# A change to a kernel

A Trainium2 kernel in raw Bass. Each change is traced through the code before it is run; then its result is given, and at the end why.

## The inputs

From the reference program:

~~~python
kernel_name = 'mk_gnn_ffn_d2_gnn_r8_7b97f5'
~~~

The reference program's inputs, by name, type and shape:

~~~text
x: float32 [1250, 512]
src: int32 [41250]
dst: int32 [41250]
edge_type_32: int32 [41250]
edge_weight1: float32 [41250, 1]
L0_gnn_bases: float32 [8, 512, 512]
L0_gnn_w_comp: float32 [32, 8]
L0_gnn_h_bias: float32 [512]
L0_ffn_w_gating: float32 [512, 16]
L0_ffn_w1: float32 [16, 512, 256]
L0_ffn_w2: float32 [16, 256, 512]
L1_gnn_wc: float32 [512, 512]
L1_gnn_wn: float32 [512, 512]
L1_gnn_bias: float32 [512]
L1_ffn_expert_weights: float32 [512, 2]
L1_ffn_expert_indices: int32 [512, 2]
L1_ffn_w1: float32 [8, 512, 256]
L1_ffn_w2: float32 [8, 256, 512]
~~~

## The kernel

This version passes the check below. Parts that the changes do not touch are left out, as marked.

~~~python
import concourse.bass as bass
from concourse import mybir
from contextlib import ExitStack
P = 128
N = 1250
F = 512
NF = F // P
NT = -(-N // P)
LAST = N - (NT - 1) * P
NP = NT * P
HALF = NT // 2
E = 41250
NREL, NBASE = 32, 8
# ... lines 14 to 16 left out
T1, EX1, TOPK, H1 = 512, 8, 2, 256
TT1 = T1 // P
EPS = 1e-5
BCH = 6
NB = -(-E // (P * BCH))
NCH = NB * BCH
TCOL = NCH + BCH
WIN = 8
W = -(-N // WIN) * WIN + WIN
PITCH = 8
ROWS = 108
RT = NCH // ROWS
THIRD = NCH // 3
CSTEP = 9
GRP = 3
WINN = 16
NGRP = BCH // GRP
PARTS = 3
NPITCH = 4
N_AHEAD = 6
N_PER = 4
EXC = EX0 - 4
# ... lines 39 to 44 stand in the diff
i32 = mybir.dt.int32
ALU = mybir.AluOpType
ACT = mybir.ActivationFunctionType
AX = mybir.AxisListType
ds = bass.ds
assert N_AHEAD + N_PER * EXC == NB and EXC % 2 == 0 and N_PER == 4 and N_AHEAD % 2 == 0
TURN = [0, 4, 8, 14, 3 * NT]
TBANK = [1, 4, 5]
TILE_AT = [6, 12, 17, 23, 28, 34, 39, 45, 50, NB]
SLOTS_ON = 3
SLOTW = P + WIN
SLOT = NF * NBASE * SLOTW
REACH = 2 * P
FAR = 4096.0
STEP, NSTEP, FW = 249, 5, REACH + WIN
def low_tile(n):
    return sum(s <= n for s in TILE_AT)
def begin(t):
    return BCH * TILE_AT[t] + 2 if t < NT - 1 else NCH
def base_at(t, k):
    return begin(t) + k * (begin(t + 1) - begin(t)) // NBASE
BESIDE = {base_at(t_, k_): (t_, k_) for t_ in range(NT - 1) for k_ in range(NBASE)}
# ... lines 67 to 70 left out
def rows(t):
    return P if t < NT - 1 else LAST
def cols(t):
    return min(P, W - t * P)
def build(nc, x, src_cols, dst_cols, wgt_cols, etype, dst_rows, bases, w_comp, h_bias, w_gating, f0_w1, f0_w2,
          wc, wn, g1_bias, x_weights, x_indices, f1_w1, f1_w2, out):
    xs_d = nc.dram_tensor("xs_d", (N, PARTS * F), bf16).ap()
# ... lines 78 to 80 left out
    with ExitStack() as ctx:
# ... lines 82 to 95 left out
        XG = BCH * PARTS * F // 2
        MID = XG + TCOL * PARTS * NBASE // 2
        with nc.sbuf_tensor("mid", [P, MID], f32) as mid:
# ... lines 99 to 102 left out
        def b(at, n):
            return big[:, at:at + n]
        ring = b(0, SLOTS_ON * SLOT + SLOT // 16)
        bases_s = [b(13056 + 2048 * k if k < 4 else 28000 + 2048 * (k - 4), 2048).rearrange("p (k f) -> p k f", k=NF) for k in range(NBASE)]
        def slot(t):
            return b((t % SLOTS_ON) * SLOT, SLOT)
        def slot3(t):
            return slot(t).rearrange("p (q w) -> p q w", w=SLOTW)
# ... lines 111 to 113 left out
        xin = [xin9[:, t] for t in range(NT - 1)] + [b(38368, F)]
        xs = b(13056, PARTS * NT * F // 2).bitcast(bf16).rearrange("p (t s f) -> p t s f", s=PARTS, f=F)
        onet = [b(at, EP // 2).bitcast(bf16) for at in (20736, 22880, 24608)]
        wgt = b(26336, TCOL)
# ... lines 118 to 124 left out
        dst_i = b(10624, TCOL).bitcast(i32)
        iota_i = b(10954, P).bitcast(i32)
        inv = b(22464, NCH)
        gaps = b(38880, NCH)
        lo_n, lo_at, up_at = b(39204, NCH), b(39528, NCH), b(39852, NCH)
        reach = b(27530, NCH)
        top3 = b(39852, NCH // GRP)
        zrow = b(21248, F)
# ... lines 133 to 139 left out
        away, base_v, col_v, col_w, fresh = [b(8704 + NCH * k, NCH) for k in range(5)]
        xg = mid[:, 0:XG].bitcast(bf16).rearrange("p (j s f) -> p j s f", j=BCH, s=PARTS)
        coef = mid[:, XG:XG + TCOL * PARTS * NBASE // 2].bitcast(bf16).rearrange("p (s c b) -> p s c b", s=PARTS, b=NBASE)
        cb = sb("cb", [P, 2, PARTS, BCH, NBASE, WIN], bf16)
        oh = sb("oh", [P, 2, BCH, WIN], bf16)
        rel = sb("rel", [P, TCOL])
        basef = sb("basef", [P, TCOL])
        basei = sb("basei", [1, NB * PITCH], i32)
        src_i = sb("src_i", [P, NCH + 2 * BCH], i32)
        dstf = sb("dstf", [P, TCOL])
# ... lines 150 to 160 left out
        wc4 = sb("wc4", [P, NBASE])
        wpart = sb("wpart", [P, PARTS, NBASE], bf16)
        qmask = sb("qmask", [P, 4])
        wbd = sb("wbd", [P, PARTS, 4, NBASE], bf16)
# ... lines 165 to 191 left out
        nT = big[:, 10240:10240 + UH * W].rearrange("p (u w) -> p u w", w=W)
        adj = big[:, 22880:22880 + NT * NP].rearrange("p (t u) -> p t u", u=NP)
        y2 = big[:, 35680:35680 + 6 * F].rearrange("p (j f) -> p j f", f=F)
        xh3 = big[:, 5120:10240].rearrange("p (t f) -> p t f", f=F)
        xT3 = big[:, 10240:11264].rearrange("p (s k n) -> p s k n", s=2, k=NF)
        beta_s = big[:, 15360:20480].rearrange("p (t f) -> p t f", f=F)
        ulo, uhi, reln = basef, dstf, rel
        base3 = sb("base3", [P, NB * NGRP])
        base3i = basei[:, 0:NB * NPITCH]
        wcs = m(0, 2048).rearrange("p (k f) -> p k f", k=NF)
        wns = m(2048, 2048).rearrange("p (k f) -> p k f", k=NF)
        cnt = sb("cnt", [P, UH])
        rcnt = sb("rcnt", [P, UH])
        w1s = [m(4096 + 2048 * s, 1024) for s in range(2)]
        w2s = [m(5120 + 2048 * s, 1024) for s in range(2)]
        xh4 = big[:, 5120:5120 + TT1 * F].rearrange("p (t f) -> p t f", f=F)
        hT1 = big[:, 12288:12288 + 4 * T1].rearrange("p (s k n) -> p s k n", s=2, k=2)
        ei = sb("ei", [P, TT1, TOPK], i32)
        ew = sb("ew", [P, TT1, TOPK])
        ef = big[:, 11300:11300 + TT1 * TOPK].rearrange("p (t k) -> p t k", k=TOPK)
        comb = big[:, 11400:11400 + TT1 * EX1].rearrange("p (t e) -> p t e", e=EX1)
# ... lines 213 to 219 stand in the diff
        exp_req exp_done mask_ready places slots_ready zrow_ready xe_zero slot_set x1_in
        xe_in0 xe_in1 xe_tp xe_out w1_in0 w1_in1 w2_in0 w2_in1 up relu down y_out y_st0 y_st1 y2_used
        n_zero n_oh n_c n_mm n_acc n_round n_ready tr tr_outa tr_outv xh3_ready alpha alpha_out beta beta_out wc_in wn_in gbias_in tp3 tp3_out
        gm g_out x4_ready tp4 tp4_high tp4_out w_high0 w_high1 w_low0 w_low1 h_high h_low up1 gelu down1 y1_used moe_in out_st dve""".split()
        S = {n: sem(n) for n in names}
        x_in = [sem(f"x_in{k}") for k in range(4)]
        et_in = [sem(f"etype_in{k}") for k in range(3)]
        base_in = [sem(f"base_in{k}") for k in range(NBASE)]
        g = [sem(f"gather{j}") for j in range(BCH)]
        gy = [sem(f"gather_out{j}") for j in range(6)]
        block = ctx.enter_context(nc.Block())
        def window_rounds(eng, k):
            eng.wait_ge(S["rounds_ready"], 1)
            return eng.value_load(rounds_i[0:1, k:k + 1], min_val=k, max_val=W // WIN)
        @block.sync
        def _(sp):
            sp.dma_start(dstr_i[0:ROWS, :, :], dst_rows.rearrange("(t p) e -> p t e", p=ROWS)).then_inc(S["rows_in"], 16)
            for k in range(3):
                sp.dma_start(xin9[:, 3 * k:3 * k + 3, :], x[3 * k * P:(3 * k + 3) * P, :].rearrange("(t p) f -> p t f", p=P)).then_inc(x_in[k], 16)
            sp.dma_start(xin[NT - 1][0:LAST, :], x[(NT - 1) * P:N, :]).then_inc(x_in[3], 16)
# ... lines 240 to 247 stand in the diff
                if n < NBASE:
                    sp.dma_start(bases_s[n], bases[n].rearrange("(k p) f -> p k f", p=P)).then_inc(base_in[n], 16)
                if n == 2:
                    sp.dma_start(hb[:], h_bias.to_broadcast([P, F])).then_inc(S["hb_in"], 16)
                    sp.dma_start(wg[:, :, :], w_gating.rearrange("(k p) e -> p k e", p=P)).then_inc(S["gate_in"], 16)
                    sp.dma_start(x1_d[N:NP, :], zrow[0:NP - N, :]).then_inc(S["xe_zero"], 16)
                if n >= Z_FROM:
                    z = n - Z_FROM
                    sp.dma_start(xe_d[z * ST:(z + 1) * ST, :], zrow[0:ST, :]).then_inc(S["xe_zero"], 16)
                for t in range(NT):
                    if n == min(TILE_AT[t] + 1, NB - 1):
                        if t >= 2:
                            sp.wait_ge(S["xt_used"], t - 1)
                        sp.dma_start(xt[0:rows(t), t % 2, :], x[t * P:t * P + rows(t), :]).then_inc(S[f"xt_in{t % 2}"], 16)
            sp.wait_ge(S["rows_done"], 1)
            for e in range(2):
                sp.dma_start(w1r[e], f0_w1[e].rearrange("(k p) h -> p k h", p=P)).then_inc(S[f"w1_in{e}"], 16)
                sp.dma_start(w2r[e], f0_w2[e].rearrange("(k p) f -> p k f", p=P)).then_inc(S[f"w2_in{e}"], 16)
            sp.wait_ge(S["tile_out0"], 16 * HALF)
            sp.wait_ge(S["tile_out1"], 16 * HALF)
            sp.dma_start(x1[:, 0:NT - 1, :], x1_d[0:(NT - 1) * P, :].rearrange("(t p) f -> p t f", p=P)).then_inc(S["x1_in"], 16)
            sp.dma_start(x1[0:LAST, NT - 1, :], x1_d[(NT - 1) * P:N, :]).then_inc(S["x1_in"], 16)
# ... lines 270 to 290 left out
            for e in range(EX1):
# ... lines 292 to 298 left out
                if e == 1:
                    sp.wait_ge(S["g_out"], NT)
                    sp.dma_start(out[T1:(NT - 1) * P, :].rearrange("(t p) f -> p t f", p=P), x1[:, TT1:NT - 1, :]).then_inc(S["out_st"], 16)
                    sp.dma_start(out[(NT - 1) * P:N, :], x1[0:LAST, NT - 1, :]).then_inc(S["out_st"], 16)
            for t in range(TT1):
                sp.wait_ge(S["y1_used"], TT1 * (EX1 - 1) + t + 1)
                sp.dma_start(out[t * P:(t + 1) * P, :], x1[:, t, :]).then_inc(S["out_st"], 16)
            sp.wait_ge(S["out_st"], 16 * (2 + TT1))
        @block.gpsimd
        def _(pool):
            nc.gpsimd.iota(iota_i[:], pattern=[[1, P]], base=0, channel_multiplier=0).then_inc(S["consts"], 1)
            nc.gpsimd.iota(part_i[:, 0:1], pattern=[[1, 1]], base=0, channel_multiplier=1).then_inc(S["consts"], 1)
            pool.dma_start(src_i[:, 0:NCH], src_cols[:, 0:NCH]).then_inc(S["src_in"], 16)
            pool.dma_start(src_i[:, NCH:NCH + 2 * BCH], src_cols[:, 0:2 * BCH]).then_inc(S["src_in"], 16)
            pool.dma_start(dst_i[:], dst_cols).then_inc(S["edges_in"], 16)
            pool.dma_start(wgt[:], wgt_cols).then_inc(S["edges_in"], 16)
            for k in range(NT):
                ch = slice(BCH * (TILE_AT[k - 1] if k else 0), BCH * TILE_AT[k])
                nc.gpsimd.memset(lo_n[:, ch], float(k * P))
                nc.gpsimd.memset(lo_at[0:1, ch], float((k % SLOTS_ON) * SLOT))
                nc.gpsimd.memset(up_at[0:1, ch], float(((k + 1) % SLOTS_ON - k % SLOTS_ON) * SLOT - P))
                near = ch.start + (BCH if k else 0)
                if k:
# ... lines 322 to 331 stand in the diff
                    pool.wait_ge(S["mm_done"], n * BCH + j + 1)
                    pool.nop(nofuse=True)
                    pool.indirect_dma_start(xg[:, j].rearrange("p s f -> p (s f)"), None, xs_d,
                                            bass.IndirectOffsetOnAxis(idx[:, h, j:j + 1], 0)).then_inc(g[j], 16)
            with pool.Fori(0, NB // 2) as i:
                for h in range(2):
                    gathers(i * 2 + h, h)
            extra = window_rounds(pool, 0)
            with pool.If(extra > 0):
                pool.wait_ge(S["tile_out0"], 16 * HALF)
                pool.wait_ge(S["tile_out1"], 16 * HALF)
                with pool.Fori(0, extra) as r:
                    with pool.Fori(0, NSTEP) as w:
                        with pool.Fori(0, NB // 2) as i:
                            for h in range(2):
                                gathers(r * (NSTEP * NB) + w * NB + i * 2 + h + NB, h)
                        for u in range(2):
                            pool.dma_start(xt[:, u, :], x1_d[ds(w * STEP + u * P, P), :]).then_inc(S["x_rows"], 16)
                        pool.wait_ge(S["x_added"], r * (2 * NSTEP) + w * 2 + 2)
                        pool.nop(nofuse=True)
                        for u in range(2):
                            pool.dma_start(x1_d[ds(w * STEP + u * P, P), :], xo[:, u, :]).then_inc(S["x_stored"], 16)
                        pool.wait_ge(S["x_stored"], r * (32 * NSTEP) + w * 32 + 32)
                for t in range(NT):
                    if t >= 2:
                        pool.wait_ge(S["re_ready"], t - 1)
                    pool.dma_start(xt[0:rows(t), t % 2, :], x1_d[t * P:t * P + rows(t), :]).then_inc(S[f"re_in{t % 2}"], 16)
            pool.end_ifs()
            pool.wait_ge(S["xe_zero"], 16 * (ZPART + 1))
            for k in range(2):
                pool.wait_ge(S["slots_ready"], k + 1)
                for t in range(NT):
                    pool.indirect_dma_start(xe_d, bass.IndirectOffsetOnAxis(slot_i[0:rows(t), k, t:t + 1], 0), xh2[0:rows(t), t, :], None,
                                            bounds_check=SLOTS - 1, oob_is_err=False).then_inc(S["slot_set"], 16)
            def expert_rows(e, h):
                pool.dma_start(xer[:, ds(3 * h, 3), :], xe_d[ds(e * CAP, CAP), :].rearrange("(s p) f -> p s f", p=ST)).then_inc(S[f"xe_in{h}"], 16)
            pool.wait_ge(S["slot_set"], 16 * 2 * NT)
            for e in range(2):
                expert_rows(e, e)
            with pool.Fori(1, EX0 // 2) as i:
                for h in range(2):
                    pool.wait_ge(S["xe_tp"], 6 * i + 3 * h - 3)
                    expert_rows(i * 2 + h, h)
            pool.wait_ge(S["y_st0"], 16 * EX0 // 2)
            pool.wait_ge(S["y_st1"], 16 * EX0 // 2)
            pool.wait_ge(S["up"], EX0)
            for n in range(2 * NT):
                if n >= 6:
                    pool.wait_ge(S["y2_used"], n - 5)
                pool.indirect_dma_start(y2[:, n % 6, :], None, ye_d, bass.IndirectOffsetOnAxis(slot_i[:, 2 + n % 2, n // 2:n // 2 + 1], 0)).then_inc(gy[n % 6], 16)
        @block.scalar
        def _(act):
            roots = [0]
            def root(a, b):
                roots[0] += 1
                act.wait_ge(S["std_req"], roots[0])
# ... lines 388 to 419 stand in the diff
            def coef_middle(k):
                act.wait_ge(S["coef_r"], k + 1)
# ... lines 422 to 431 stand in the diff
            def tile_columns(t):
                act.wait_ge(S["tp"], t + 1)
                if t >= 2:
                    act.wait_ge(S["logits"], t - 1)
                nc.scalar.copy(xT[:, t % 2, :, 0:rows(t)], ps[7][:].rearrange("p (k n) -> p k n", k=NF)[:, :, 0:rows(t)]).then_inc(S["tp_out"], 1)
            def tile_logits(t):
                act.wait_ge(S["logits"], t + 1)
                nc.scalar.copy(lgs[:, t, :], ps[7][:, 0:EX0]).then_inc(S["lg_out"], 1)
            def tile_stored(t):
                root(t, t + 1)
                if t + SLOTS_ON < NT:
                    act.wait_ge(S["folded"], t + 1)
                    nc.scalar.memzero(slot(t)).then_inc(S["slot_zero"], 1)
                act.wait_ge(S["xt_used"], t + 1)
                act.dma_start(x1_d[t * P:t * P + rows(t), :], xo[0:rows(t), t % 2, :]).then_inc(S[f"tile_out{t % 2}"], 16)
            for n in range(NB):
                for t in range(NT - 1):
# ... lines 449 to 454 stand in the diff
                    coef_middle(n // 2)
                for t in range(NT - 2):
                    if n == rows_at(t) // BCH + 1:
                        tile_columns(t)
                        tile_logits(t)
            tile_columns(NT - 2)
            tile_logits(NT - 2)
            tile_stored(NT - 1)
            tile_columns(NT - 1)
            tile_logits(NT - 1)
            extra = window_rounds(act, 0)
            with act.If(extra > 0):
                with act.Fori(0, extra) as r:
                    with act.Fori(0, NSTEP) as w:
                        with act.Fori(0, NB // 2) as i:
                            for h in range(2):
                                next_rows(r * (NSTEP * NB) + w * NB + i * 2 + h + NB, h, i * (2 * BCH) + (h + 2) * BCH)
                for t in range(NT):
                    act.wait_ge(S["re_req"], t + 1)
                    nc.scalar.activation(std[:, t:t + 1], mv[:, t:t + 1, 1], ACT.Sqrt, bias=eps[:]).then_inc(S["re_done"], 1)
                    act.wait_ge(S["re_tp"], t + 1)
                    nc.scalar.copy(xT[:, t % 2, :, 0:rows(t)], ps[7][:].rearrange("p (k n) -> p k n", k=NF)[:, :, 0:rows(t)]).then_inc(S["re_tp_out"], 1)
# ... lines 477 to 482 left out
            nc.scalar.memzero(big[:, 10240:10240 + UH * W]).then_inc(S["n_zero"], 1)
# ... lines 484 to 499 left out
            act.wait_ge(S["tile_out0"], 16 * HALF)
            act.wait_ge(S["tile_out1"], 16 * HALF)
# ... lines 502 to 528 left out
            def own_columns(t):
# ... lines 530 to 532 left out
                nc.scalar.copy(xT3[:, t % 2, :, 0:rows(t)], ps[t % 2][:].rearrange("p (k n) -> p k n", k=NF)[:, :, 0:rows(t)]).then_inc(S["tp3_out"], 1)
            def neighbour_out(t):
                act.wait_ge(S["beta"], t + 1)
                nc.scalar.copy(beta_s[0:rows(t), t, :], ps[6 + t % 2][0:rows(t), :]).then_inc(S["beta_out"], 1)
            for t in range(NT):
                root(t, t + 1)
# ... lines 539 to 556 left out
            root(0, TT1)
# ... lines 558 to 576 left out
        def _(pe):
# ... lines 578 to 585 left out
            pe.wait_ge(S["wbd_ready"], 1)
            def coefficients(k):
                pe.wait_ge(S["onet_ready"], k + 1)
                for u in range(3):
                    n = 3 * k + u
                    if n >= 2:
                        pe.wait_ge(S["coef_out"], n - 1)
                    for j in range(CSTEP):
                        for s in range(PARTS):
                            ins = MM(ps[6 + n % 2][:, j * 32:(j + 1) * 32], onet[k][:, (u * CSTEP + j) * P:(u * CSTEP + j + 1) * P],
                                     wbd[:, s].rearrange("p q b -> p (q b)"), start=s == 0, stop=s == PARTS - 1)
                    ins.then_inc(S["coef_mm"], 1)
            def products(n, h, j, built):
# ... lines 599 to 602 left out
                for f in range(NF):
                    for s in range(PARTS):
                        for c in range(PARTS - s):
                            ins = MM(ps[j][:, f * 64:(f + 1) * 64], xg[:, j, s, f * P:(f + 1) * P],
                                     cb[:, h, c, j].rearrange("p b w -> p (b w)"),
                                     start=s + c == 0, stop=s == PARTS - 1)
                ins.then_inc(S["mm_done"], 1)
            def tile_product(t, base):
                bank = ps[6] if t < NT - 1 else ps[0]
                if base == 0:
# ... lines 613 to 617 left out
                    if t == 0:
                        pe.wait_ge(S["coef_out"], 9)
                if t == 0:
                    pe.wait_ge(base_in[base], 16)
                for k in range(NF):
                    ins = MM(bank[0:rows(t), :], slot3(t)[:, k * NBASE + base, 0:rows(t)], bases_s[base][:, k, :],
# ... lines 624 to 626 left out
            def transpose_tile(t):
# ... lines 628 to 630 left out
                for k in range(NF):
                    ins = nc.tensor.transpose(ps[7][:, k * P:k * P + rows(t)], xh2[0:rows(t), t, k * P:(k + 1) * P], ident[0:rows(t), 0:rows(t)])
# ... lines 633 to 640 left out
            coefficients(0)
            for n in range(NB):
# ... lines 643 to 652 left out
                if n in (0, 2):
                    coefficients(n // 2 + 1)
# ... lines 655 to 663 left out
            with pe.If(extra > 0):
# ... lines 665 to 678 left out
                for t in range(NT):
# ... lines 680 to 682 left out
                    for k in range(NF):
                        ins = nc.tensor.transpose(ps[7][:, k * P:k * P + rows(t)], xh2[0:rows(t), t, k * P:(k + 1) * P], ident[0:rows(t), 0:rows(t)])
# ... lines 685 to 789 left out
            def neighbour_product(t):
# ... lines 791 to 793 left out
                for k in range(NF):
                    ins = MM(ps[6 + t % 2][0:rows(t), :], xT3[:, t % 2, k, 0:rows(t)], wns[:, k, :], start=k == 0, stop=k == NF - 1)
                ins.then_inc(S["beta"], 1)
            def own_product(t):
                if t >= 2:
                    pe.wait_ge(S["alpha_out"], t - 1)
                for k in range(NF):
                    ins = MM(ps[2 + t % 2][0:rows(t), :], xT3[:, t % 2, k, 0:rows(t)], wcs[:, k, :], start=k == 0, stop=k == NF - 1)
                ins.then_inc(S["alpha"], 1)
            for t in range(NT):
# ... lines 804 to 806 left out
                for k in range(NF):
                    ins = nc.tensor.transpose(ps[t % 2][:, k * P:k * P + rows(t)], xh3[0:rows(t), t, k * P:(k + 1) * P], ident[0:rows(t), 0:rows(t)])
# ... lines 809 to 818 left out
            for t in range(NT):
                if t >= 6:
                    pe.wait_ge(S["g_out"], t - 5)
                for u in range(NT):
                    ins = MM(ps[t % 6][0:rows(t), :], adj[0:rows(u), u, t * P:t * P + rows(t)], beta_s[0:rows(u), u, :], start=u == 0, stop=u == NT - 1)
# ... lines 824 to 861 left out
        def _(dve):
            V = nc.vector
            chain = [0]
            def link(ins):
                chain[0] += 1
                ins.then_inc(S["dve"], 1)
                dve.wait_ge(S["dve"], chain[0])
            roots = [0]
            def moments(t, src):
                link(V.bn_stats(stats[0:rows(t), :], src))
                link(V.bn_aggr(mv[0:rows(t), t, :], stats[0:rows(t), :]))
            def inverse_std(a, b):
                roots[0] += 1
                V.engine_nop().then_inc(S["std_req"], 1)
                dve.wait_ge(S["std_done"], roots[0])
                link(V.reciprocal(rstd[:, a:b], std[:, a:b]))
            def normalize(t, dst, src):
                return V.tensor_scalar(dst, src, mv[0:rows(t), t, 0:1], rstd[0:rows(t), t:t + 1], ALU.subtract, ALU.mult)
# ... lines 880 to 883 left out
            dve.wait_ge(S["consts"], 2)
# ... lines 885 to 887 left out
            V.tensor_copy(part[:], part_i[:]).then_inc(S["part_ready"], 1)
            dve.wait_ge(S["part_ready"], 1)
# ... lines 890 to 893 left out
            link(V.tensor_copy(dstr[0:ROWS], dstr_i[0:ROWS]))
            link(V.scalar_tensor_tensor(out=dstm[0:ROWS], in0=dstr[0:ROWS], scalar=float(N), in1=dstr[0:ROWS], op0=ALU.is_lt, op1=ALU.mult))
            link(V.tensor_reduce(mins[:, 0, :], dstr[0:ROWS], AX.X, ALU.min))
            link(V.tensor_reduce(mins[:, 1, :], dstm[0:ROWS], AX.X, ALU.max))
            link(V.tensor_copy(minb[:, :, :], mins[:, 0, :].unsqueeze(2).to_broadcast([ROWS, RT, P])))
            V.tensor_copy(maxb[:, :, :], mins[:, 1, :].unsqueeze(2).to_broadcast([ROWS, RT, P])).then_inc(S["base_mm"], 1)
            def coefficients(k):
                for u in range(3):
                    n = k * 3 + u
                    dve.wait_ge(S["coef_mm"], n + 1)
                    at_ = slice(u * 4 * CSTEP, (u + 1) * 4 * CSTEP)
                    ws = slice(k * THIRD + u * 4 * CSTEP, k * THIRD + (u + 1) * 4 * CSTEP)
                    V.tensor_tensor(coeff[:, at_, :], ps[6 + n % 2][:, 0:CSTEP * 32].rearrange("p (c b) -> p c b", b=NBASE),
                                    wgt[:, ws].unsqueeze(2).to_broadcast([P, 4 * CSTEP, NBASE]), ALU.mult).then_inc(S["coef_out"], 1)
            def coef_rest(k):
                dve.wait_ge(S["coef_h"], k + 1)
                V.tensor_tensor(coeff, coeff, coef[:, 0, k * THIRD:(k + 1) * THIRD], ALU.subtract).then_inc(S["coef_r"], 1)
            def coef_low(k):
                dve.wait_ge(S["coef_m"], k + 1)
                link(V.tensor_tensor(coef[:, 2, k * THIRD:(k + 1) * THIRD], coeff, coef[:, 1, k * THIRD:(k + 1) * THIRD], ALU.subtract))
            def tile_moments(t):
# ... lines 915 to 926 stand in the diff
                dve.wait_ge(S["split_h"], t + 1)
# ... lines 928 to 998 stand in the diff
            def columns(table, at, n, top):
                return nc.values_load_multi_w_load_instructions(
                    table[0:1, ds(at, n)], engines=(mybir.EngineType.DVE,), min_val=0, max_val=top,
                    skip_runtime_bounds_check_because="the table is clamped to the accumulators")[1]
            def build_c(b, h, n):
                V.tensor_tensor(oh[:, h], rel[:, ds(b * BCH, BCH)].unsqueeze(2).to_broadcast([P, BCH, WIN]), io8, ALU.is_equal).then_inc(S["oh_done"], 1)
                dve.wait_ge(S["oh_done"], n + 1)
                for s in range(PARTS):
                    ins = V.tensor_tensor(cb[:, h, s], oh[:, h].unsqueeze(2).to_broadcast([P, BCH, NBASE, WIN]),
                                          coef[:, s, ds(b * BCH, BCH), :].unsqueeze(3).to_broadcast([P, BCH, NBASE, WIN]), ALU.mult)
                ins.then_inc(S["c_ready"], 1)
            def add_window(n, j, a):
                dve.wait_ge(S["mm_done"], n * BCH + j + 1 + BCH)
                dve.wait_ge(S["acc_done"], n * BCH + j + BCH)
                V.tensor_tensor(a, ps[j][:, 0:256].rearrange("p (fb w) -> p fb w", w=WIN), a, ALU.add).then_inc(S["acc_done"], 1)
            def fold(t):
                dve.wait_ge(S["acc_done"], BCH + BCH * TILE_AT[t])
                a = slot3(t + 1)[:, :, 0:WIN]
                V.tensor_tensor(a, slot3(t)[:, :, P:SLOTW], a, ALU.add).then_inc(S["folded"], 1)
                dve.wait_ge(S["folded"], t + 1)
            def tile_rows(t):
                r_ = rows(t)
# ... lines 1021 to 1024 left out
                if t >= 2:
                    dve.wait_ge(S[f"tile_out{t % 2}"], 16 * (t // 2))
                V.tensor_tensor(xo_, (ps[6] if t < NT - 1 else ps[0])[0:r_, :], xt_, ALU.add).then_inc(S["xt_used"], 1)
                dve.wait_ge(S["xt_used"], t + 1)
                moments(t, xo_)
                inverse_std(t, t + 1)
                normalize(t, xh2[0:r_, t, :], xo_).then_inc(S["tile_ready"], 1)
            def rounds_known():
                top = lo_at
                link(V.tensor_tensor(top, gaps, basef[:, 0:NCH], ALU.add))
                link(V.tensor_reduce(base3[:], basef[:, 0:NCH].rearrange("p (g c) -> p g c", c=GRP), AX.X, ALU.min))
                link(V.tensor_reduce(top3[:], top.rearrange("p (g c) -> p g c", c=GRP), AX.X, ALU.max))
                link(V.tensor_tensor(top3[:], top3[:], base3[:], ALU.subtract))
                link(V.tensor_reduce(gap[:, 1:2], top3[:], AX.X, ALU.max))
                link(V.tensor_reduce(gap[:, 0:1], gaps, AX.X, ALU.max))
                link(V.tensor_copy(gap_i[:], gap[:]))
                link(V.tensor_single_scalar(gap_i[:, 0:1], gap_i[:, 0:1], 3, ALU.logical_shift_right))
                link(V.tensor_single_scalar(gap_i[:, 1:2], gap_i[:, 1:2], 4, ALU.logical_shift_right))
                link(V.tensor_copy(gap[:], gap_i[:]))
                link(V.tensor_reduce(top3[:, 0:1], inv, AX.X, ALU.max))
                link(V.scalar_tensor_tensor(out=top3[:, 0:1], in0=gap[:, 0:1], scalar=1.0, in1=top3[:, 0:1], op0=ALU.is_ge, op1=ALU.max))
                link(V.tensor_scalar(gap[:], gap[:], 1.0, None, ALU.add))
# ... lines 1047 to 1062 stand in the diff
                    add_window(n, j, ring[:, ds(col[j], SLOT)].rearrange("p (q w) -> p q w", w=SLOTW)[:, :, 0:WIN])
                    for t in range(NT - 1):
                        if n * BCH + j == rows_at(t):
                            tile_rows(t)
                if n in (2, 4):
                    coef_low(n // 2)
                if n in (0, 2):
# ... lines 1070 to 1075 stand in the diff
            extra = window_rounds(dve, 0)
            with dve.If(extra > 0):
                V.tensor_single_scalar(fresh, inv, 0.0, ALU.is_equal)
                dve.drain()
                with dve.Fori(0, extra) as r:
                    V.tensor_single_scalar(base_v, basef[:, 0:NCH], float(STEP * NSTEP - 1), ALU.min)
                    V.tensor_copy(col_v, basef[:, 0:NCH])
                    with dve.Fori(0, NSTEP) as w:
                        dve.drain()
                        V.tensor_single_scalar(away, base_v, 0.0, ALU.is_lt)
                        V.tensor_tensor(rel[:, 0:NCH], dstf[:, 0:NCH], basef[:, 0:NCH], ALU.subtract)
                        V.memset(b(0, NF * NBASE * FW), 0.0)
                        dve.drain()
                        V.scalar_tensor_tensor(out=away, in0=base_v, scalar=float(STEP), in1=away, op0=ALU.is_ge, op1=ALU.add)
                        dve.drain()
                        V.tensor_tensor(away, away, fresh, ALU.add)
                        dve.drain()
                        V.scalar_tensor_tensor(out=rel[:, 0:NCH], in0=away, scalar=FAR, in1=rel[:, 0:NCH], op0=ALU.mult, op1=ALU.add)
                        V.scalar_tensor_tensor(out=col_w[0:1, :], in0=away[0:1, :], scalar=0.0, in1=col_v[0:1, :], op0=ALU.is_equal, op1=ALU.mult)
                        dve.drain()
                        V.tensor_copy(column_table, col_w[0:1, :].rearrange("o (b j) -> o b j", j=BCH))
                        V.tensor_single_scalar(base_v, base_v, -float(STEP), ALU.add)
# ... lines 1098 to 1100 left out
                        with dve.Fori(0, NB // 2) as i:
                            for h in range(2):
# ... lines 1103 to 1105 left out
                                col = columns(basei, c * PITCH, BCH, REACH)
# ... lines 1107 to 1113 left out
                    V.tensor_single_scalar(basef[:, 0:NCH], basef[:, 0:NCH], float(WIN), ALU.add)
                    V.memset(fresh, 0.0)
                    dve.drain()
                for t in range(NT):
                    r_ = rows(t)
# ... lines 1119 to 1131 left out
            relf = reln[:, 0:NCH].rearrange("p (g c) -> p g c", c=GRP)
            link(V.memset(reln[:, NCH:TCOL], 0.0))
            link(V.tensor_tensor(relf, dstf[:, 0:NCH].rearrange("p (g c) -> p g c", c=GRP), base3[:].unsqueeze(2).to_broadcast([P, NCH // GRP, GRP]), ALU.subtract))
            link(V.tensor_single_scalar(usrc, src_i[:, 0:TCOL], P - 1, ALU.bitwise_and))
            link(V.tensor_single_scalar(hsrc, src_i[:, 0:TCOL], 7, ALU.logical_shift_right))
# ... lines 1137 to 1146 left out
            link(V.tensor_scalar(sm(15), sm(15), float(N), None, ALU.is_lt))
            dve.wait_ge(S["lg_out"], NT)
            V.engine_nop().then_inc(S["rows_done"], 1)
            lg = lgs
            link(V.tensor_reduce(sm(0), lg, AX.X, ALU.max))
            V.tensor_tensor(G(1), lg, bc(sm(0)), ALU.subtract).then_inc(S["exp_req"], 1)
# ... lines 1153 to 1240 left out
            def combine(t):
                r_ = rows(t)
# ... lines 1243 to 1249 left out
                V.engine_nop().then_inc(S["std_req"], 1)
            def norm3(t):
# ... lines 1252 to 1254 left out
                normalize(t, xh3[0:rows(t), t, :], x1[0:rows(t), t, :]).then_inc(S["xh3_ready"], 1)
            def add_alpha(t):
                dve.wait_ge(S["alpha"], t + 1)
                V.tensor_tensor(x1[0:rows(t), t, :], ps[2 + t % 2][0:rows(t), :], x1[0:rows(t), t, :], ALU.add).then_inc(S["alpha_out"], 1)
            for n in range(0, TURN[1], 2):
                adjacency(n)
            link(V.tensor_reduce(cnt[:], nT[:, :, 0:N], AX.X, ALU.add))
# ... lines 1262 to 1276 left out
            for t in range(NT):
                ins = V.tensor_tensor(x1[0:rows(t), t, :], x1[0:rows(t), t, :], gbias[0:rows(t), :], ALU.add)
            link(ins)
            def low(dst, src, high, done):
                V.tensor_tensor(dst, src, high.bitcast(f32), ALU.subtract).then_inc(done, 1)
# ... lines 1282 to 1286 left out
            def graph_out(t):
                r_ = rows(t)
# ... lines 1289 to 1299 left out
            for t in range(TT1):
                dve.wait_ge(S["tp4_high"], t + 1)
                cols_t = slice(t * P, (t + 1) * P)
# ... lines 1303 to 1327 left out
def kernel(**inputs):
# ... lines 1329 to 1336 left out
    arrays = {
        "x": a["x"],
        "src_cols": np.ascontiguousarray(padded(a["src"], TCOL, 0).T),
        "dst_cols": np.ascontiguousarray(padded(a["dst"], TCOL, N).T),
        "wgt_cols": np.ascontiguousarray(padded(a["edge_weight1"], TCOL, 0).T),
        "etype": padded(a["edge_type_32"], NCH, 0).reshape(NCH // 4, 4, P).transpose(1, 0, 2).reshape(4, NCH * P // 4),
        "dst_rows": padded(a["dst"], NCH, N),
# ... lines 1344 to 1352 left out
    out = nc.dram_tensor("out", (N, F), f32, kind="ExternalOutput").ap()
# ... lines 1354 to 1356 left out
~~~

## The check

Each version is built for the chip and then run in the instruction-level simulator with its race detector on. The run must end, and the outputs must be finite and agree with the reference within bounds. A version can fail by a data race, a semaphore race, a deadlock, NaN or inf, wrong values, a read of memory that it has not written, or a refusal by the build. The simulator fills memory that was never written with NaN and refuses most reads of bytes that still belong to an earlier tile. The race detector takes semaphore waits and drains, with what follows from them, as order. Queue order serves between TensorE's matmuls and transposes, except in the row-tile case below; on another engine it does not order a compute instruction's write after an earlier compute instruction's read, whatever the distance. It also counts as data races, when nothing orders them, two engines on one PSUM bank and 32-partition quadrant, reads included; two matmuls from different row tiles of one tiling mode into one bank and quadrant; and two Pool instructions in which different Q7 cores both read or both write the same 16 partitions, the cores being counted from each operand's start partition. A wait on an engine's compute instruction covers its earlier compute instructions. Most reads of SBUF or PSUM bytes last written under another tensor's name are refused, padding included.

## Change 1, to the kernel above

~~~diff
--- before.py
+++ after.py
@@ -39,6 +39,7 @@
 NOSLOT = 8192.0
 X4_AT, H4_AT, W4_AT = 7168, 22880, 35680
 UH = NT
+GROUPS = [0, 3, 6, NT]
 f32 = mybir.dt.float32
 f32r = mybir.dt.float32r
 bf16 = mybir.dt.bfloat16
@@ -213,7 +214,7 @@
         combt = big[:, 11500:11500 + TT1 * TOPK * EX1].rearrange("p (t k e) -> p t k e", k=TOPK, e=EX1)
         ps = [ctx.enter_context(nc.psum_tensor(f"ps{i}", [P, 512], f32)) for i in range(8)]
         names = """src_in edges_in rows_in w_in hb_in
-        consts norm_ready normed split_h split_r split_m xs_ready_v xs_ready_p xs_out tables part_ready wbd_ready onet_ready
+        consts norm_ready normed split_h split_r split_m xs_ready xs_out tables part_ready wbd_ready onet_ready
         coef_mm coef_out coef_h coef_r coef_m base_mm base_known rounds_ready scratch_free ring_zero slot_zero oh_done c_ready mm_done acc_done folded idx_ready
         tile_mm xt_in0 xt_in1 xt_used tile_ready tile_out0 tile_out1 std_req std_done gate_in tp tp_out logits lg_out rows_done
         x_agg x_sums x_rows x_added x_stored re_in0 re_in1 re_req re_done re_ready re_tp re_tp_out re_logits re_lg
@@ -240,8 +241,13 @@
             for k in range(3):
                 for q in range(4):
                     sp.dma_start(etb[k][32 * q:32 * q + 32, :], etype[q:q + 1, k * EP:(k + 1) * EP].to_broadcast([32, EP])).then_inc(et_in[k], 16)
+            for a, z in ((0, 5), (5, 8), (8, 9)):
+                sp.wait_ge(S["xs_ready"], z)
+                sp.dma_start(xs_d[a * P:z * P, :].rearrange("(t p) f -> p t f", p=P), xs[:, a:z].rearrange("p t s f -> p t (s f)")).then_inc(S["xs_out"], 16)
+            sp.wait_ge(S["xs_ready"], NT)
+            sp.dma_start(xs_d[(NT - 1) * P:N, :], xs[0:LAST, NT - 1].rearrange("p s f -> p (s f)")).then_inc(S["xs_out"], 16)
             sp.wait_ge(S["scratch_free"], 1)
-            sp.wait_ge(S["xs_out"], 48)
+            sp.wait_ge(S["xs_out"], 64)
             sp.wait_ge(S["zrow_ready"], 1)
             for n in range(NB):
                 sp.wait_ge(S["mm_done"], BCH + n * BCH)
@@ -322,10 +328,7 @@
                     nc.gpsimd.memset(reach[:, ch.start:near], float(P))
                 ins = nc.gpsimd.memset(reach[:, near:ch.stop], float(REACH))
             ins.then_inc(S["tables"], 1)
-            for t in (1, 3, 5, 7):
-                pool.wait_ge(S["split_m"], t + 1)
-                nc.gpsimd.tensor_tensor(xs[0:rows(t), t, 2], xin[t][0:rows(t), :], xs[0:rows(t), t, 1], ALU.subtract).then_inc(S["xs_ready_p"], 1)
-            pool.wait_ge(S["xs_out"], 48)
+            pool.wait_ge(S["xs_out"], 64)
             def gathers(n, h):
                 pool.wait_ge(S["idx_ready"], n + 1)
                 for j in range(BCH):
@@ -388,32 +391,28 @@
                 nc.scalar.activation(std[:, a:b], mv[:, a:b, 1], ACT.Sqrt, bias=eps[:]).then_inc(S["std_done"], 1)
             for q in range(4):
                 act.dma_start(wc4[32 * q:32 * q + 32, :], w_comp).then_inc(S["w_in"], 16)
-            nc.scalar.memzero(b(0, 2 * SLOT)).then_inc(S["ring_zero"], 1)
             def middle(t):
                 act.wait_ge(S["split_r"], t + 1)
                 nc.scalar.copy(xs[0:rows(t), t, 1], xin[t][0:rows(t), :]).then_inc(S["split_m"], 1)
             for t in range(NT):
-                if t % HALF == 0:
-                    root(t, t + HALF)
-                    act.wait_ge(S["norm_ready"], t // HALF + 1)
+                for k in range(3):
+                    if t == GROUPS[k]:
+                        if k == 0:
+                            root(t, GROUPS[1])
+                        act.wait_ge(S["norm_ready"], k + 1)
                 nc.scalar.activation(xin[t][0:rows(t), :], xin[t][0:rows(t), :], ACT.Identity, bias=shift[0:rows(t), t:t + 1], scale=rstd[0:rows(t), t:t + 1]).then_inc(S["normed"], 1)
                 act.wait_ge(S["normed"], t + 1)
                 nc.scalar.copy(xs[0:rows(t), t, 0], xin[t][0:rows(t), :]).then_inc(S["split_h"], 1)
-                if t % HALF:
+                for k in range(1, 3):
+                    if t == GROUPS[k - 1] + 1:
+                        root(GROUPS[k], GROUPS[k + 1])
+                if t:
                     middle(t - 1)
-                if t % HALF == HALF - 1:
-                    middle(t)
-                if t == HALF + 1:
-                    act.wait_ge(S["xs_ready_v"], 3)
-                    act.wait_ge(S["xs_ready_p"], 2)
-                    act.dma_start(xs_d[0:HALF * P, :].rearrange("(t p) f -> p t f", p=P), xs[:, 0:HALF].rearrange("p t s f -> p t (s f)")).then_inc(S["xs_out"], 16)
+            middle(NT - 1)
             act.wait_ge(S["src_in"], 32)
             for h in range(2):
                 nc.scalar.copy(idx[:, h, :], src_i[:, h * BCH:(h + 1) * BCH]).then_inc(S["idx_ready"], 1)
-            act.wait_ge(S["xs_ready_v"], 6)
-            act.wait_ge(S["xs_ready_p"], 4)
-            act.dma_start(xs_d[HALF * P:(NT - 1) * P, :].rearrange("(t p) f -> p t f", p=P), xs[:, HALF:NT - 1].rearrange("p t s f -> p t (s f)")).then_inc(S["xs_out"], 16)
-            act.dma_start(xs_d[(NT - 1) * P:N, :], xs[0:LAST, NT - 1].rearrange("p s f -> p (s f)")).then_inc(S["xs_out"], 16)
+            nc.scalar.memzero(slot(0)).then_inc(S["ring_zero"], 1)
             def coef_high(k):
                 act.wait_ge(S["coef_out"], 3 * k + 3)
                 nc.scalar.copy(coef[:, 0, k * THIRD:(k + 1) * THIRD], coeff).then_inc(S["coef_h"], 1)
@@ -422,10 +421,7 @@
                 nc.scalar.copy(coef[:, 1, k * THIRD:(k + 1) * THIRD], coeff).then_inc(S["coef_m"], 1)
             coef_high(0)
             coef_middle(0)
-            act.wait_ge(S["scratch_free"], 1)
-            nc.scalar.memzero(zrow).then_inc(S["zrow_ready"], 1)
-            act.wait_ge(S["base_known"], 1)
-            nc.scalar.memzero(slot(2)).then_inc(S["ring_zero"], 1)
+            nc.scalar.memzero(slot(1)).then_inc(S["ring_zero"], 1)
             def next_rows(n, h, ahead):
                 act.wait_ge(S["mm_done"], n * BCH + 2 * BCH)
                 nc.scalar.copy(idx[:, h, :], src_i[:, ds(ahead, BCH)]).then_inc(S["idx_ready"], 1)
@@ -449,6 +445,11 @@
                     if n == rows_at(t) // BCH:
                         tile_stored(t)
                 next_rows(n, n % 2, (n + 2) * BCH)
+                if n == 0:
+                    act.wait_ge(S["base_known"], 1)
+                    nc.scalar.memzero(slot(2)).then_inc(S["ring_zero"], 1)
+                    act.wait_ge(S["scratch_free"], 1)
+                    nc.scalar.memzero(zrow).then_inc(S["zrow_ready"], 1)
                 if n in (1, 3):
                     coef_high(n // 2 + 1)
                 if n in (2, 4):
@@ -915,12 +916,12 @@
                 if t % 3 == 0:
                     dve.wait_ge(x_in[t // 3], 16)
                 moments(t, xin[t][0:rows(t), :])
-                if t % HALF == HALF - 1:
+                if t + 1 in GROUPS:
                     V.engine_nop().then_inc(S["std_req"], 1)
-            def half_ready(half):
+            def group_ready(k):
                 roots[0] += 1
                 dve.wait_ge(S["std_done"], roots[0])
-                at_ = slice(HALF * half, HALF * half + HALF)
+                at_ = slice(GROUPS[k], GROUPS[k + 1])
                 link(V.reciprocal(rstd[:, at_], std[:, at_]))
                 V.scalar_tensor_tensor(out=shift[:, at_], in0=mv[:, at_, 0], scalar=-1.0, in1=rstd[:, at_], op0=ALU.mult, op1=ALU.mult).then_inc(S["norm_ready"], 1)
             def rest(t):
@@ -928,71 +929,72 @@
                 V.tensor_tensor(xin[t][0:rows(t), :], xin[t][0:rows(t), :], xs[0:rows(t), t, 0], ALU.subtract).then_inc(S["split_r"], 1)
             def lowest(t):
                 dve.wait_ge(S["split_m"], t + 1)
-                V.tensor_tensor(xs[0:rows(t), t, 2], xin[t][0:rows(t), :], xs[0:rows(t), t, 1], ALU.subtract).then_inc(S["xs_ready_v"], 1)
+                V.tensor_tensor(xs[0:rows(t), t, 2], xin[t][0:rows(t), :], xs[0:rows(t), t, 1], ALU.subtract).then_inc(S["xs_ready"], 1)
             def relations(k):
                 dve.wait_ge(et_in[k], 64)
                 V.tensor_scalar(onet[k], etb[k], part[:, 1:2], None, ALU.is_equal).then_inc(S["onet_ready"], 1)
-            for t in range(6):
+            def part_bits(k):
+                link(V.tensor_copy(wpart[:, k, :], wc4[:]))
+                if k < 2:
+                    link(V.tensor_tensor(wc4[:], wc4[:], wpart[:, k, :], ALU.subtract))
+            def own_low(t):
+                rest(t + 1)
+                lowest(t)
+            column_table = basei[:].rearrange("o (b j) -> o b j", j=PITCH)[:, :, 0:BCH]
+            for t in range(3):
                 tile_moments(t)
-            half_ready(0)
+            tile_moments(3)
+            group_ready(0)
+            tile_moments(4)
+            tile_moments(5)
+            rest(0)
+            group_ready(1)
             tile_moments(6)
+            own_low(0)
             tile_moments(7)
-            rest(0)
+            own_low(1)
             tile_moments(8)
-            rest(1)
+            own_low(2)
             tile_moments(9)
-            rest(2)
-            lowest(0)
+            own_low(3)
+            group_ready(2)
+            own_low(4)
             dve.wait_ge(S["w_in"], 64)
-            link(V.tensor_copy(wpart[:, 0, :], wc4[:]))
-            link(V.tensor_tensor(wc4[:], wc4[:], wpart[:, 0, :], ALU.subtract))
-            link(V.tensor_copy(wpart[:, 1, :], wc4[:]))
-            rest(3)
-            link(V.tensor_tensor(wc4[:], wc4[:], wpart[:, 1, :], ALU.subtract))
-            link(V.tensor_copy(wpart[:, 2, :], wc4[:]))
+            for k in range(PARTS):
+                part_bits(k)
             for k in range(PARTS):
                 ins = V.tensor_tensor(wbd[:, k], wpart[:, k, :].unsqueeze(1).to_broadcast([P, 4, NBASE]),
                                       qmask[:].unsqueeze(2).to_broadcast([P, 4, NBASE]), ALU.mult)
             ins.then_inc(S["wbd_ready"], 1)
-            rest(4)
-            lowest(2)
-            half_ready(1)
-            lowest(4)
+            own_low(5)
             dve.wait_ge(S["edges_in"], 32)
             link(V.tensor_copy(dstf[:], dst_i[:]))
             dve.wait_ge(S["base_mm"], 2)
             link(V.tensor_copy(basef[:, 0:NCH], ps[5][:, 0:NCH]))
-            rest(5)
+            own_low(6)
             link(V.tensor_tensor(gaps, ps[4][:, 0:NCH], basef[:, 0:NCH], ALU.subtract))
             dve.wait_ge(S["tables"], 1)
             link(V.tensor_tensor(lo_n, basef[:, 0:NCH], lo_n, ALU.subtract))
-            rest(6)
+            own_low(7)
             link(V.tensor_single_scalar(inv, lo_n, 0.0, ALU.is_lt))
+            own_low(8)
+            lowest(9)
+            link(V.memset(coef[:, :, NCH:TCOL, :], 0.0))
+            relations(0)
             link(V.tensor_tensor(reach, lo_n, reach, ALU.is_ge))
             link(V.tensor_tensor(inv, inv, reach, ALU.add))
             link(V.memset(rel[:, NCH:TCOL], FAR))
-            rest(7)
             link(V.tensor_tensor(rel[:, 0:NCH], dstf[:, 0:NCH], basef[:, 0:NCH], ALU.subtract))
             link(V.scalar_tensor_tensor(out=rel[:, 0:NCH], in0=inv, scalar=FAR, in1=rel[:, 0:NCH], op0=ALU.mult, op1=ALU.add))
-            rest(8)
+            coefficients(0)
             link(V.scalar_tensor_tensor(out=lo_n[0:1, :], in0=inv[0:1, :], scalar=0.0, in1=lo_n[0:1, :], op0=ALU.is_equal, op1=ALU.mult))
             link(V.scalar_tensor_tensor(out=up_at[0:1, :], in0=lo_n[0:1, :], scalar=float(P), in1=up_at[0:1, :], op0=ALU.is_ge, op1=ALU.mult))
-            rest(9)
-            lowest(6)
+            dve.wait_ge(S["coef_out"], 3)
+            coef_rest(0)
             link(V.tensor_tensor(lo_n[0:1, :], lo_n[0:1, :], lo_at[0:1, :], ALU.add))
-            column_table = basei[:].rearrange("o (b j) -> o b j", j=PITCH)[:, :, 0:BCH]
             V.tensor_tensor(column_table, lo_n[0:1, :].rearrange("o (b j) -> o b j", j=BCH), up_at[0:1, :].rearrange("o (b j) -> o b j", j=BCH),
                             ALU.add).then_inc(S["base_known"], 1)
             dve.wait_ge(S["base_known"], 1)
-            lowest(8)
-            lowest(9)
-            link(V.memset(coef[:, :, NCH:TCOL, :], 0.0))
-            for k in range(3):
-                relations(k)
-            coefficients(0)
-            dve.wait_ge(S["coef_out"], 3)
-            V.engine_nop().then_inc(S["scratch_free"], 1)
-            coef_rest(0)
             coef_low(0)
             dve.sem_inc(S["acc_done"], BCH)
             io8 = iota[:, 0:WIN].unsqueeze(1).to_broadcast([P, BCH, WIN])
@@ -1047,16 +1049,18 @@
                 link(V.tensor_tensor(gap[:, 0:1], gap[:, 0:1], top3[:, 0:1], ALU.mult))
                 V.tensor_copy(rounds_i[:], gap[0:1, :]).then_inc(S["rounds_ready"], 1)
             build_c(0, 0, 0)
-            dve.wait_ge(S["ring_zero"], 1)
+            dve.wait_ge(S["ring_zero"], 2)
             for n in range(NB):
                 build_c(n + 1, 1 - n % 2, n + 1)
+                if n == 0:
+                    relations(1)
                 col = columns(basei, n * PITCH, BCH, 2 * SLOT + P)
                 for t in range(NT - 1):
                     if n == TILE_AT[t]:
                         fold(t)
                     if n == TILE_AT[t] + 1:
                         if t == 0:
-                            dve.wait_ge(S["ring_zero"], 2)
+                            dve.wait_ge(S["ring_zero"], 3)
                         elif t + SLOTS_ON - 1 < NT:
                             dve.wait_ge(S["slot_zero"], t)
                 for j in range(BCH):
@@ -1070,6 +1074,10 @@
                     coefficients(n // 2 + 1)
                 if n in (1, 3):
                     coef_rest(n // 2 + 1)
+                if n == 0:
+                    relations(2)
+                    dve.wait_ge(S["onet_ready"], 3)
+                    V.engine_nop().then_inc(S["scratch_free"], 1)
                 if n == 5:
                     rounds_known()
             tile_rows(NT - 1)
~~~

### Trace

1. Hunks in order.
 - `GROUPS = [0, 3, 6, NT]` is a new constant.
 - `xs_ready` replaces `xs_ready_v` and `xs_ready_p`.
 - SP now issues four `xs_d` stores and waits `xs_out` 64.
 - Pool loses its odd-tile `tensor_tensor` on `xs` and waits 64.
 - ACT norms in three groups, loses its two waits on each old semaphore and its `xs_d` stores, and zeroes slots 0, 1 and 2 separately. `zrow` moves to n == 0.
 - DVE gets `group_ready`, all ten `lowest`, a new interleaving and `coefficients(0)`/`coef_rest(0)` earlier.
 - The `ring_zero` waits before and in the DVE loop become 2 and 3, `relations(1)` and `relations(2)` move to n == 0, and `scratch_free` follows them.

2. Constants: N = 1250 gives NT = 10, LAST = 98, HALF = 5. NB = ceil(41250/768) = 54, NCH = 324, TCOL = 330, THIRD = 108, SLOT = 4·8·136 = 4352. Slots are 0..4352, 4352..8704 and 8704..13056. `xs` is 13056..20736 and `onet` starts at 20736, 22880, 24608. `GROUPS` is [0, 3, 6, 10].

3. Do the root counts of DVE and ACT match? DVE raises `std_req` when `t + 1 in GROUPS`: t = 2, 5, 9, three times. ACT calls root(0,3) at t = 0, root(3,6) at t = 1 (`GROUPS[0] + 1`) and root(6,10) at t = 4, three times. DVE's `group_ready` adds three to its own `roots`. Later `inverse_std` and `tile_stored` continue from 3 on both sides. The counts agree.

4. Does the norm pipeline deadlock?
 - DVE runs moments 0 to 3, so `std_req` = 1. ACT answers with `std_done` 1, and `group_ready(0)` sets `norm_ready` 1.
 - ACT norms tile 0 (`split_h` 1) and tile 1 (`split_h` 2), then waits `std_req` 2. DVE reaches it with `tile_moments(5)`, which stands before `rest(0)`.
 - `rest(0)` needs `split_h` 1; `group_ready(1)` needs `std_done` 2. ACT's `middle(0)` follows that root and needs `split_r` 1, already given.
 - `own_low(0)`: `rest(1)` needs `split_h` 2, `lowest(0)` needs `split_m` 1. Both are met.
 - `own_low(2)`: `rest(3)` needs `split_h` 4, so ACT t = 3 with `norm_ready` 2, given. `lowest(2)` needs `middle(2)`, run at t = 3, with `split_r` 3 given.
 - ACT t = 4 gives `split_h` 5 before root(6,10), which waits `std_req` 3. `tile_moments(9)` stands before `own_low(3)`, so `middle(3)` follows.
 - End: `own_low(8)` does `rest(9)` and `lowest(8)`; `middle(9)` after the loop meets `split_r` 10, then `lowest(9)`. No cycle.

5. Is anything in the norm phase unordered? ACT writes `xin[t]` only after `norm_ready`, behind the linked `bn_stats`. `std` and `rstd` are touched in disjoint column ranges per group. `rest(t)` follows `split_h`, `middle` follows `split_r`, and `lowest` follows `split_m`. Ordered throughout.

6. Are the `xs_d` stores complete? The ranges 0..5, 5..8, 8..9 and tile 9 cover all rows. SP waits `xs_ready` 5, 8, 9 and 10, raised by DVE alone in the order t = 0..9. A store therefore has all three parts: part 0 and part 1 are implied by `split_h` and `split_m`. `xs_out` totals 4·16 = 64 and both waits use the full 64. The Trainium skill's DMA page says only the full count means all data landed, and a partial wait on a shared semaphore would be unsafe; no partial wait exists. Pool's gathers come after 64, which also implies every read of `xin` by `lowest`, should `xg` share those bytes.

7. Does SP stall something needed earlier? Its x and etype loads stand before the new waits. `w_comp` comes from ACT, edges from Pool. SP's next items, the bases, are first needed at `base_at(0,0)` = 6·6 + 2 = 38. No cycle.

8. DVE table part: `reach` is computed from `lo_n` before `lo_n` is masked, `inv` is linked before it, and `up_at` uses the masked `lo_n` before `lo_at` is added. `part_bits` does the same three splits, each linked. `relations(0)` needs `et_in[0]` 64 and writes 20736..22464, clear of `xs` and of `inv` at 22464.

9. The `coeff` chain: `coefficients(0)` raises `coef_out` to 3, and ACT's `coef_high(0)` waits 3. `coef_rest(0)` waits `coef_h`, `coef_middle(0)` waits `coef_r`, `coef_low(0)` waits `coef_m`. ACT's order before that is idx copies and `memzero(slot(0))`, both free to finish. `build_c(0)` follows. At n = 0 `coefficients(1)` overwrites `coeff` after `coef_m` 1. Closed.

10. Ring zeroing: the passing code zeroed slots 0 and 1 at the start, so nothing live sits there. ACT raises `ring_zero` at slot 0, slot 1 and slot 2 in order; DVE waits 2 before its first window. For n < 6 windows lie in slots 0 and 1; for n = 6 `reach` is P, keeping it in slot 1. At n = 7 the wait is 3. Slot 2 holds `dst_i` and `iota_i`; its zeroing still follows `base_known`.

11. Does `scratch_free` moving to n = 0 deadlock? DVE at n = 0 does `build_c(1)`, `relations(1)`, six windows, `coefficients(1)`, `relations(2)`, then `scratch_free`. The windows need products of n = 0, fed by idx copies made earlier. `coefficients(1)` needs PE with `onet_ready` 2, already raised. ACT's `next_rows(0)` waits `mm_done` 12, and only afterwards ACT waits `scratch_free`; DVE needs nothing from ACT meanwhile. PE's `coefficients(2)` at n = 2 finds `onet_ready` 3.

12. Does the later `relations` read overwritten bytes? `etb` is left out, but bases load only after `scratch_free`, which now follows `onet_ready` 3. `zrow` at 21248..21760 lies in `onet[0]`; DVE waited `coef_mm` 3 before, and ACT waits `scratch_free`. SP waits `zrow_ready`. The place of `part` is left out; `relations` reads `part[:, 1:2]` after slot 2 may be zeroed, and nothing printed puts it there.

13. Forecast: no printed line shows a fault. The riskiest access is `relations(2)` on `etb[2]` late, closed by `dve.wait_ge(S["onet_ready"], 3)` before `scratch_free`. The unseen places of `etb` and `part` leave some doubt. The version is expected to pass.

Verdict before the run: it passes the check (chance of passing: 83 in 100).

### Result

The version passed the check. It also gave the right result on a Trainium2 chip.

## Why change 1 passed

A near version deadlocked:

~~~text
DeadlockException: Deadlock detected!
simulate(): machine quiescent with 21 timeline(s) still parked — deadlock:
  core 0 I-13156: parked on SemWait { wait: SyncWait { sync_type: semaphore, id: 142, ant_name: Some("std_done"), wait_mode: sem_ge_imm, wait_value: Some(2), wait_reg: None }, receive_overhead_ns: 7 }
  core 0 I-1693: parked on SemWait { wait: SyncWait { sync_type: semaphore, id: 115, ant_name: Some("wbd_ready"), wait_mode: sem_ge_imm, wait_value: Some(1), wait_reg: None }, receive_overhead_ns: 12 }
[cut]
~~~

From that version to this one:

~~~diff
--- before.py
+++ after.py
@@ -398,9 +398,13 @@
                 for k in range(3):
                     if t == GROUPS[k]:
-                        root(t, GROUPS[k + 1])
+                        if k == 0:
+                            root(t, GROUPS[1])
                         act.wait_ge(S["norm_ready"], k + 1)
                 nc.scalar.activation(xin[t][0:rows(t), :], xin[t][0:rows(t), :], ACT.Identity, bias=shift[0:rows(t), t:t + 1], scale=rstd[0:rows(t), t:t + 1]).then_inc(S["normed"], 1)
                 act.wait_ge(S["normed"], t + 1)
                 nc.scalar.copy(xs[0:rows(t), t, 0], xin[t][0:rows(t), :]).then_inc(S["split_h"], 1)
+                for k in range(1, 3):
+                    if t == GROUPS[k - 1] + 1:
+                        root(GROUPS[k], GROUPS[k + 1])
                 if t:
                     middle(t - 1)
~~~

The place that could most easily break is the loop between DVE and ACT over the grouped square roots. DVE raises `std_req` 2 in `tile_moments(5)`, runs `rest(0)`, then `group_ready(1)` waits for `std_done` 2. Only after that does it reach `own_low(0)`, whose `rest(1)` raises `split_r` to 2.

In this version ACT runs `root(3, 6)` at t = 1, under `if t == GROUPS[k - 1] + 1:`, ahead of `middle(0)`. `std_done` therefore reaches 2 without any later `split_r`. The third root, at t = 4, likewise precedes `middle(3)`; `std_req` 3 comes from `tile_moments(9)`, ahead of `own_low(3)`.

The near version called `root(t, GROUPS[k + 1])` at t = 3. ACT must first finish `middle(1)` at t = 2, which waits for `split_r` 2. DVE was at `std_done` 2 and could not run `rest(1)`, so the two waited on each other. The message shows I-13156 parked on `std_done` 2, likely `group_ready(1)`. I-1693 on `wbd_ready` 1 is likely PE, a consequence, since DVE raises it later. ACT's own wait is cut from the message.

The rule comes from the code: each engine executes its waits in program order, so a signal placed behind a wait that needs it never fires.

The trace in hindsight. Step 4 decided it: it put ACT's second root behind `split_h` 2 but before `middle(0)`, and the third before `middle(3)`, which is exactly what the near version lacked. Step 3's counts of three roots on each side hold. Step 13 named `relations(2)` on `etb[2]` as the riskiest access; the near run points instead to the root order that step 4 had closed. Step 12 rested on the left-out places of `etb` and `part`; the passing run settles that doubt for the simulator, and the chip run gave right values.

To carry over. When normalisation is regrouped across two engines, walk both programs together and check that each request is answered before the answering engine reaches a wait which the requester satisfies only after that answer.
